# A change to a kernel

A Trainium2 kernel in raw Bass. Each change is traced through the code before it is run; then its result is given, and at the end why.

## The inputs

From the reference program:

~~~python
kernel_name = 'mk_decoder_postln_d4_seqx_r8_d1dc69'
~~~

The reference program's inputs, by name, type and shape:

~~~text
x: float32 [8, 128, 128]
ctx_1024: float32 [8, 128, 128]
mask_Bx1xSxS2_bk1: bool [8, 1, 128, 128]
L0_attn_Wk: float32 [128, 128]
L0_attn_Wv: float32 [128, 128]
L0_attn_Wr: float32 [128, 128]
L0_attn_time_decay: float32 [128]
L0_attn_time_first: float32 [128]
L0_xattn_gamma_media: float32 [128]
L0_xattn_beta_media: float32 [128]
L0_xattn_gamma_lat: float32 [128]
L0_xattn_beta_lat: float32 [128]
L0_xattn_Wq: float32 [128, 1024]
L0_xattn_bq: float32 [1024]
L0_xattn_Wkv: float32 [128, 2048]
L0_xattn_bkv: float32 [2048]
L0_xattn_Wo: float32 [1024, 128]
L0_xattn_bo: float32 [128]
L0_ffn_router_w: float32 [8, 128]
L0_ffn_w13: float32 [8, 128, 512]
L0_ffn_w2: float32 [8, 256, 128]
L1_attn_rot_w: float32 [3, 128]
L1_attn_scale: float32 [1]
L1_attn_bias: float32 []
L1_xattn_Wq: float32 [128, 128]
L1_xattn_bq: float32 [128]
L1_xattn_Wk: float32 [128, 128]
L1_xattn_bk: float32 [128]
L1_xattn_Wv: float32 [128, 128]
L1_xattn_bv: float32 [128]
L1_xattn_Wo: float32 [128, 128]
L1_xattn_bo: float32 [128]
L1_ffn_w_gate: float32 [384, 128]
L1_ffn_w_up: float32 [384, 128]
L1_ffn_w_down: float32 [128, 384]
L2_attn_mix_k: float32 [1, 1, 128]
L2_attn_mix_v: float32 [1, 1, 128]
L2_attn_mix_r: float32 [1, 1, 128]
L2_attn_W_key: float32 [128, 128]
L2_attn_W_value: float32 [128, 128]
L2_attn_W_receptance: float32 [128, 128]
L2_attn_W_output: float32 [128, 128]
L2_attn_time_decay: float32 [16]
L2_attn_time_first: float32 [16]
L2_xattn_wq: float32 [128, 128]
L2_xattn_bq: float32 [128]
L2_xattn_wk: float32 [128, 128]
L2_xattn_bk: float32 [128]
L2_xattn_wv: float32 [128, 128]
L2_xattn_bv: float32 [128]
L2_xattn_wo: float32 [128, 128]
L2_xattn_bo: float32 [128]
L2_ffn_ln1_w: float32 [128]
L2_ffn_ln2_w: float32 [128]
L2_ffn_wq: float32 [128, 128]
L2_ffn_wk: float32 [128, 64]
L2_ffn_wv: float32 [128, 64]
L2_ffn_wo: float32 [128, 128]
L2_ffn_router_w: float32 [128, 8]
L2_ffn_w_gate: float32 [8, 128, 448]
L2_ffn_w_up: float32 [8, 128, 448]
L2_ffn_w_down: float32 [8, 448, 128]
L3_attn_A_log: float32 [64]
L3_attn_WB: float32 [64, 128]
L3_attn_WC: float32 [128, 64]
L3_attn_D: float32 [128]
L3_attn_Wg: float32 [64, 128]
L3_attn_bg: float32 [64]
L3_attn_Wout: float32 [128, 128]
L3_attn_bout: float32 [128]
L3_attn_gamma: float32 [128]
L3_attn_beta: float32 [128]
L3_ffn_router_w: float32 [160, 128]
L3_ffn_expert_bias: float32 [160]
L3_ffn_w_gate: float32 [160, 64, 128]
L3_ffn_w_down: float32 [160, 128, 64]
L3_ffn_w_gate_shared: float32 [64, 128]
L3_ffn_w_down_shared: float32 [128, 64]
~~~

## The kernel

This version passes the check below. Parts that the changes do not touch are left out, as marked.

~~~python
from contextlib import ExitStack
import concourse.bass as bass
from concourse import mybir
F32 = mybir.dt.float32
F32R = mybir.dt.float32r
BF16 = mybir.dt.bfloat16
U8 = mybir.dt.uint8
U32 = mybir.dt.uint32
I32 = mybir.dt.int32
ALU = mybir.AluOpType
ACT = mybir.ActivationFunctionType
AX = mybir.AxisListType
P = 128
B = 8
T = B * P
HALF = T // 2
HB = B // 2
NH, HD = 16, 8
ROWG = 4
GH = NH // ROWG
XH = 8
E = 8
NE, TOPK = 160, 8
GROUPS, CHUNKS = 10, 8
SLOTS = 4
LEAD = 2
EPS = 1e-5
VAR_DOWN = 2.0 ** -64
NB = 2 * T // P + E - 1
ROUND = 1.5 * 2.0 ** 23
QMAX = 32767.0
NEG = -1e15
PACK = [
    ("center", P), ("mean", P), ("ident", P),
    ("l0_wk", P), ("l0_wr", P), ("l0_wv", P), ("l0_td", 1),
    ("x0_wq", XH * P), ("x0_wk", XH * P), ("x0_wv", XH * P), ("x0_wo", XH * P),
    ("x0_bq", XH), ("x0_bv", XH), ("x0_bo", 1), ("x0_gm", 1), ("x0_bm", 1), ("x0_gl", 1), ("x0_bl", 1),
    ("m0_router", E),
    ("l1_rc", 3), ("l1_rs", 3), ("l1_scale", 1), ("l1_bias", 1), ("swap", P),
    ("headmask", GH), ("x1_wq", P), ("x1_wk", P), ("x1_wv", P), ("x1_wo", P),
    ("x1_bq", 1), ("x1_bk", 1), ("x1_bv", 1), ("x1_bo", 1),
    ("f1_gate", 3 * P), ("f1_up", 3 * P), ("f1_down", 3 * P),
    ("l2_mk", 1), ("l2_mv", 1), ("l2_mr", 1), ("l2_td", 1), ("l2_tf", 1),
    ("l2_wk", P), ("l2_wv", P), ("l2_wr", P), ("l2_wo", P), ("l2_gather", 2 * P - NH), ("l2_spread", B * P), ("l2_tdh", 1), ("l2_tfh", 1),
# ... lines 45 to 51 stand in the diff
]
PACK_AT = {}
PACK_COLS = 0
for _name, _cols in PACK:
    PACK_AT[_name] = (PACK_COLS, _cols)
    PACK_COLS += _cols
PIECES = ["x0_wq", "m0_router", "headmask", "l2_mk", "f2_ln1", None]
PIECE_ENDS = [PACK_AT[n][0] if n else PACK_COLS for n in PIECES]
M0_CH, M0_ROWS = 2, 128
M2_HID, M2_CH, M2_ROWS = 448, 4, 112
M2_COLS = 2 * M2_HID + M2_CH * P
# ... lines 63 to 69 stand in the diff
RING = 1408
ARENA = 27792
PARTS = 9600
PARTS_COLS = 4 * RING + 6 * T + 4 * HALF
def program(nc, xT_in, ctxT_in, ctx_in, mask_in, pack_in, sel8_in, count_in, empty_in, caus_in, identb_in,
            m0_up_in, m0_down_in, m2_in, m3_in, out):
    ctx = ExitStack()
    slots_x = nc.dram_tensor("slots_x", (SLOT_ROWS, ROW), F32, kind="Internal").ap()
    slots_y = nc.dram_tensor("slots_y", (2 * T + SLOT_ROWS, P), F32, kind="Internal").ap()
    m3_comb = nc.dram_tensor("m3_comb", (NE, T), F32, kind="Internal").ap()
    with ctx:
        def sb(name, shape, dt=F32):
            return ctx.enter_context(nc.sbuf_tensor(name, shape, dt))
        sems = {}
        def S(name):
            if name not in sems:
                sems[name] = ctx.enter_context(nc.semaphore(name))
            return sems[name]
        ps = ctx.enter_context(nc.psum_tensor("ps", [P, 8, 512], F32))
        pack = sb("pack", [P, PACK_COLS])
        def W(name, lo=0, n=None):
            at, cols = PACK_AT[name]
            return pack[:, at + lo:at + (cols if n is None else lo + n)]
        xT = sb("xT", [P, T])
        ctxT = sb("ctxT", [P, T])
        ctx_tm = sb("ctx_tm", [P, T])
        mask8 = sb("mask8", [P, T], U8)
        maskb = sb("maskb", [P, T], BF16)
        caus = sb("caus", [P, P], BF16)
        identb = sb("identb", [P, P], BF16)
        sel8 = sb("sel8", [P, E * P], BF16)
        upto = sb("upto", [P, 2, P], BF16)
        hsum = sb("hsum", [P, T])
        sq = sb("sq", [P, T])
        rstd = sb("rstd", [P, T])
        small = sb("small", [P, 64])
        eps5 = small[:, 0:1]
        eps6 = small[:, 1:2]
        eps_down = small[:, 54:55]
# ... lines 109 to 113 left out
        with ExitStack() as overlaid:
            overlaid.enter_context(nc.sbuf_tensor("below_parts", [P, PARTS], F32))
            parts = overlaid.enter_context(nc.sbuf_tensor("parts", [P, PARTS_COLS], F32R))
        arena = sb("arena", [P, ARENA])
        def A(lo, *shape):
            n = 1
            for s in shape:
                n *= s
            v = arena[:, lo:lo + n]
            if len(shape) == 2:
                v = v.rearrange("p (a b) -> p a b", a=shape[0])
            elif len(shape) == 3:
                v = v.rearrange("p (a b c) -> p a b c", a=shape[0], b=shape[1])
            elif len(shape) == 4:
                v = v.rearrange("p (a b c d) -> p a b c d", a=shape[0], b=shape[1], c=shape[2])
            return v
# ... lines 130 to 136 left out
            def link(ins):
                count[0] += 1
                ins.then_inc(S(name), 1)
                eng.wait_ge(S(name), count[0])
# ... lines 141 to 243 left out
        m_lg = A(0, B, E)
        m_e = A(64, B, E)
        m_mx = A(128, B)
        m_top = A(192, B, E)
        m_left = A(256, B, E)
        m_w = A(1280, B, E)
        m_s = A(1344, B)
        m_z = A(1352, B)
        m_d = A(1360, B)
        m_parts = A(1408, B * P // 2).bitcast(BF16).rearrange("p (b c) -> p b c", b=B)
        m_wT = A(1920, T // 2).bitcast(BF16)
        m_sg = A(2432, 2, HALF)
        zeros = sb("zeros", [P, HALF], BF16)
        def parts_of(lo, n, cols):
            return parts[:, lo:lo + n * cols].rearrange("p (a b) -> p a b", a=n)
        m_wh, m_wl = parts_of(0, 2, RING), parts_of(2 * RING, 2, RING)
        m_xh, m_xl = parts[:, 4 * RING:4 * RING + T], parts[:, 4 * RING + T:4 * RING + 2 * T]
        m_xwh, m_xwl = parts_of(4 * RING + 2 * T, 2, T), parts_of(4 * RING + 4 * T, 2, T)
        m_hh, m_hl = parts_of(4 * RING + 6 * T, 2, HALF), parts_of(4 * RING + 6 * T + 2 * HALF, 2, HALF)
        m_x2 = A(8576, T)
        s_w = A(9600, E, M2_COLS)
        s_wflat = A(9600, E * M2_COLS)
        s_xs = A(20864, NB, ROW)
        s_to = A(20864, NB * ROW).bitcast(U32).rearrange("p (j c) -> p j c", j=NB)
        s_rows = A(23936, 2, B, ROW)
        s_dest = A(23936, 2 * B * ROW).bitcast(U32).rearrange("p (k b c) -> p k b c", k=2, b=B)
        s_yab = A(23936, 2, B, P)
        s_h = A(3456, 2, M2_HID)
        s_hT = A(4352, 2, HALF)
        s_xT = A(5376, 2, P)
        s_mask = A(5632, (B + 1) * E // 2).bitcast(BF16)
        s_v = A(5696, B, E)
        s_t = A(5760, B, E)
        s_mx = A(5824, B)
        s_sum = A(5832, B)
        s_nb = A(5840, E)
        s_end = A(5848, E)
        s_begin = A(5856, E)
        s_wk = A(5864, 2, B)
# ... lines 283 to 289 stand in the diff
        g_n = small[:, 14:17]
        g_n2 = small[:, 17:20]
        g_a = small[:, 20:21]
        g_b = small[:, 21:22]
        g_rot = A(19584, 3, P)
        g_t = A(19968, 3, P)
        g_q = A(20352, T)
        g_k = A(21376, T)
        g_v = A(22400, B, P)
        g_z = A(23424, B, P)
        g_pt = A(24448, B, P)
        g_av = A(25472, B, P)
        g_sq = A(26496, B, P)
        g_mx = A(27520, B)
        g_sm = A(27528, B)
        g_rc = A(27536, B)
        g_in = A(27544, B)
        q_w = A(25024, 36, 32)
        q_wT = A(26176, 9, P)
        q_ab = A(27328, 36)
        q_sc = A(27364, 36)
        q_inv = A(27400, 36)
        q_part = A(0, 2, 6)
        q_x = A(2432, T)
        q_up = A(3456, 3 * T)
        q_gate = A(6528, 3 * T)
        q_sig = A(9600, 3 * T)
        q_col = small[:, 24:29]
        q_s = small[:, 32:37]
        q_i = small[:, 40:45]
        ones1 = sb("ones1", [1, P])
        ones8 = sb("ones8", [P, GH, 4 * HD])
        q_top = sb("q_top", [1, 8])
        ones8_flat = ones8[:, :, :].rearrange("p a b -> p (a b)")
        r_prev = A(19584, B, P)
        r_ekv = A(19584, T)
        r_diff = A(20608, T)
        r_den = A(20608, P)
        r_k = A(21632, T)
        r_v = A(22656, T)
        r_r = A(23680, T)
        r_sig = r_r
        r_ek = A(24704, T)
        r_sa = A(25728, B, P + 1)
        r_sb = A(26760, P + 1)
        r_dec = small[:, 48:49]
        r_u = small[:, 49:50]
        r_e = small[:, 50:51]
        h_dec, h_u, h_e = small[:, 22:23], small[:, 23:24], small[:, 29:30]
        r_now = sb("r_now", [P, 2, P])
        s_sig = A(0, T)
        s_u = A(1024, T)
        s_st = A(2048, T)
        s_hn = A(4096, T)
        s_a = small[:, 51:52]
        d_r = A(0, T)
        d_s = A(1024, T)
        d_w = small[:, 52:53]
        d_e = small[:, 53:54]
        e_a = A(0, T)
        t_p = A(0, B, NE)
        t_rep = A(1280, B, NE)
        t_top = A(2560, B, TOPK)
        t_s = A(2624, B)
        t_w = A(2688, B, NE)
        t_scaled = A(3968, B, NE)
        t_rows = A(5248, T)
        t_last = A(6272, T)
        t_sg = A(23424, 2, HALF)
        t_sh = A(24448, T)
        t_c = A(0, SLOTS, T)
        def bankb(n):
            return ps[:, n, :].bitcast(BF16)
        CREDIT = {"a_pt": 1, "m_down": 1}
        def credited(eng, *names):
            for name in names:
                eng.sem_inc(S(name), CREDIT.get(name, 1))
        WAVES, UNITS = 2 * B, (E * 2 * M0_CH, NB)
        LEFT = {"a_kproj": 2, "a_qproj": 2, "a_q_ready": 2, "a_k_ready": 2, "a_kb0": GH, "a_kb1": GH, "a_vproj": 1, "a_v_ready": 1,
                "a_scores": WAVES, "a_mx": WAVES, "a_z": WAVES, "a_p": WAVES, "a_turned": WAVES,
                "a_pt": WAVES, "a_weighed": B, "a_rec": B, "a_oT": B, "a_rope_k": 0, "a_rope_q": 0,
                "m_logits": 1, "m_lg": 1, "m_e": 1, "m_pad": 1, "m_parts": (3, 4), "m_wturned": 1, "m_wT": 1, "m_spread": (2 * E, NB), "m_xw": (2 * E, NB),
                "m_xwh": (2 * E, NB), "m_xwl": (2 * E, NB),
                "m_xh": 2, "m_xl": 2, "m_wh": (2 * E, 2), "m_split": (E, 1),
                "m_gate": UNITS, "m_silu": UNITS, "m_up": UNITS, "m_hid": UNITS, "m_hh": UNITS, "m_hl": UNITS, "m_down": (UNITS[0] - 2, 0),
                "m_load0": (16 * E, 64), "m_load1": (16 * E, 16), **{f"m_c{slot}": (0, 16) for slot in range(SLOTS)}}
        RUN = {"x1": ("a", 0), "x2": ("a", 1), "f2": ("a", 2), "slots": ("a", 3), "m0": ("m", 0), "m2": ("m", 1), "m3": ("m", 2)}
        def R(t, name):
            return S(RUN[t][0] + name)
        def waits(eng, t):
            kind, run = RUN[t]
            def before(name):
                left = LEFT[kind + name]
                return sum(left[0:run]) if isinstance(left, tuple) else run * left
            return lambda name, v: eng.wait_ge(S(kind + name), v + before(name) + CREDIT.get(kind + name, 0))
        def credited_once(eng, t, *names):
            if RUN[t][1] == 0:
                credited(eng, *(RUN[t][0] + name for name in names))
        def narrow_keys_tensor(pe, t):
            piece(pe, t + "_wk")
            pe.wait_ge(S("ctx_loaded"), 16)
            for p in range(2):
                nc.tensor.matmul(bank(6 + p), W(t + "_wk"), half(ctxT, p), start=True, stop=True).then_inc(R(t, "_kproj"), 1)
        def narrow_values_tensor(pe, t, src, first):
            for b in range(B):
                ins = nc.tensor.matmul(ps[:, first + b // HB, (b % HB) * P:(b % HB + 1) * P], src[:, b * P:(b + 1) * P], W(t + "_wv"),
                                       start=True, stop=True, skip_group_check=True)
            ins.then_inc(R(t, "_vproj"), 1)
        def narrow_tensor(pe, t, qsrc, rope, mask, wo, done="y_ready"):
            wait = waits(pe, t)
            mm = nc.tensor.matmul
            if rope:
                for p in range(2):
                    pe.wait_ge(S("f2_h"), p + 1)
                    for first, names, signal in ((4, ("_wk", "_wkr"), "_kproj"), (0, ("_wq", "_wqr"), "_qproj")):
                        for k, name in enumerate(names):
                            ins = mm(bank(first + 2 * k + p), W(t + name), half(qsrc, p), start=True, stop=True)
                        ins.then_inc(R(t, signal), 1)
                wait("_rope_k", 4)
                narrow_values_tensor(pe, t, qsrc, 6)
            else:
                for p in range(2):
                    mm(bank(2 + p), W(t + "_wq"), half(qsrc, p), start=True, stop=True).then_inc(R(t, "_qproj"), 1)
            def scores(b, v):
                for r in range(2 * v, 2 * v + 2):
# ... lines 415 to 417 left out
                for r in range(2 * v, 2 * v + 2):
                    at = slice(32 * r, 32 * r + 32)
                    ins = mm(bank(r), a_q[at, b * P:(b + 1) * P], a_kb[at, :, b * P:(b + 1) * P],
# ... lines 421 to 428 left out
            def weigh(b):
# ... lines 430 to 432 left out
                for n in range(GH):
                    for r in range(ROWG):
                        at = (b * NH + r * GH + n) * 4 * HD - n * HD
                        mm(ps[32 * r:32 * r + 32, 6 + b % 2, 0:P], a_vflat[:, at:at + 4 * HD], a_pt[:, b % 2, r * GH + n, :],
# ... lines 437 to 512 left out
        def narrow_rope_vector(dve, t):
            wait = waits(dve, t)
            for p in range(2):
                for k, (first, proj, part) in enumerate(((4, "_kproj", "_rope_k"), (0, "_qproj", "_rope_q"))):
                    wait(proj, p + 1)
                    for m, tab in enumerate(("cos", "sin")):
# ... lines 519 to 526 left out
        def narrow_vector(dve, t, meanwhile=None):
            wait = waits(dve, t)
            def maxima(v, w):
                wait("_scores", w + 1)
                sc = ps[:, 2 * v:2 * v + 2, :].rearrange("p a (g k) -> p (a g) k", g=4)
                nc.vector.tensor_reduce(a_mx[:, v], sc, AX.X, ALU.max).then_inc(R(t, "_mx"), 1)
# ... lines 533 to 557 left out
        def input_high(act, t, src, ready):
            for p in range(2):
                ready(p)
                nc.scalar.activation(half(m_xh, p), half(src, p), ACT.Copy).then_inc(R(t, "_xh"), 1)
        def input_low(eng, engine, t, src):
            for p in range(2):
                waits(eng, t)("_xh", p + 1)
                engine.tensor_tensor(half(m_xl, p), half(src, p), half(m_xh, p), ALU.subtract).then_inc(R(t, "_xl"), 1)
        def split_weights(pool, t, slot, areas, count):
            for rows, cols in areas:
                ins = nc.gpsimd.tensor_tensor(m_wh[0:rows, slot, cols], ring[0:rows, slot, cols],
# ... lines 569 to 571 left out
            for rows, cols in areas:
                ins = nc.gpsimd.tensor_tensor(m_wl[0:rows, slot, cols], ring[0:rows, slot, cols], m_wh[0:rows, slot, cols], ALU.subtract)
            ins.then_inc(R(t, "_split"), 1)
# ... lines 575 to 594 left out
        def route_vector(dve, t, zterm, link):
# ... lines 596 to 598 left out
            link(V.tensor_reduce(m_mx, lg, AX.X, ALU.max))
# ... lines 600 to 609 left out
            if zterm:
                link(V.tensor_reduce(m_z, m_e, AX.X, ALU.add))
            link(V.scalar_tensor_tensor(out=m_w, in0=m_left, scalar=1.0, in1=m_e, op0=ALU.is_equal, op1=ALU.mult))
            link(V.tensor_reduce(m_s, m_w, AX.X, ALU.add))
# ... lines 614 to 626 left out
            V.tensor_copy(m_wT, bankb(3)).then_inc(R(t, "_wT"), 1)
        def spread_bank(e, p):
            return 6 if isinstance(e, int) and e == 0 and p == 1 else 7
        def mix_tensor(pe, t, CH, ROWS):
# ... lines 631 to 640 left out
            def weights(slot, at, n, rows=P):
                return m_wh[0:rows, slot, at:at + n], m_wl[0:rows, slot, at:at + n]
            def gate(e, slot, u, n):
                c, p = u // 2, u % 2
                if u == 0:
                    wait("_split", e + 1)
                if not isinstance(n, int) or n >= 1:
                    wait("_silu", n)
                mm3(ps[0:ROWS, 2, :], *weights(slot, c * ROWS, ROWS), half(m_xh, p), half(m_xl, p), True, True).then_inc(R(t, "_gate"), 1)
# ... lines 650 to 679 left out
            wait("_wT", 1)
# ... lines 681 to 767 left out
            split(1, 1)
            with pool.Fori(1, E // 2) as i:
                for slot in range(2):
                    waits(pool, t)("_down", UPE * (2 * i + slot - 1))
                    split(2 * i + slot, slot)
        def mix_load(sp, t, up_in, down_in, CH, ROWS):
            def load(e, slot):
                sp.dma_start(ring[:, slot, 0:2 * CH * ROWS], up_in[bass.ds(e, 1), :, :].rearrange("e p n -> p (e n)")).then_inc(R(t, f"_load{slot}"), 16)
                sp.dma_start(ring[0:ROWS, slot, 2 * CH * ROWS:2 * CH * ROWS + CH * P],
                             down_in[bass.ds(e, 1), :, :].rearrange("e p n -> p (e n)")).then_inc(R(t, f"_load{slot}"), 16)
            load(0, 0)
            load(1, 1)
            with sp.Fori(1, E // 2) as i:
                for slot in range(2):
                    waits(sp, t)("_split", 2 * i + slot - 1)
                    load(2 * i + slot, slot)
        def sorted_load(sp):
            sp.dma_start(slots_x, empty_in).then_inc(R("m2", "_load1"), 16)
            sp.wait_ge(S("f2_attn"), 2)
            for e in range(0, E, 2):
                sp.dma_start(s_w[:, e:e + 2, :], m2_in[e:e + 2].rearrange("e p n -> p e n")).then_inc(R("m2", "_load0"), 16)
            sp.wait_ge(S("s_scattered"), 16 * 2 * B)
            for n in range(len(LOADS) - 1):
                lo, hi = LOADS[n], LOADS[n + 1]
                sp.dma_start(s_xs[:, lo:hi, :], slots_x[1 + P * lo:1 + P * hi, :].rearrange("(j s) c -> s j c", s=P)).then_inc(R("m2", f"_c{n}"), 16)
        def sorted_tables(sp):
            sp.wait_ge(S("s_out"), 16 * NB)
            for p in range(2):
                for k in range(2):
                    lo = T * k + HALF * p
                    sp.dma_start(s_yab[:, k, HB * p:HB * (p + 1), :],
                                 slots_y[lo:lo + HALF, :].rearrange("(b t) f -> t b f", t=P)).then_inc(R("slots", ("_z", "_p")[p]), 16)
        def sorted_gpsimd(pool):
            pool.wait_ge(S("f2_attn"), 2)
            nc.gpsimd.iota(s_dest[:, :, :, P], [[T, 2], [P, B]], channel_multiplier=1).then_inc(R("m2", "_split"), 1)
            waits(pool, "m2")("_split", 1)
            waits(pool, "m2")("_load1", 16)
            waits(pool, "m2")("_parts", 4)
            waits(pool, "m2")("_xh", 2)
            for k in range(2):
                for b in range(B):
                    nc.gpsimd.indirect_dma_start(slots_x, bass.IndirectOffsetOnAxis(ap=s_idx[:, k, b:b + 1], axis=0),
                                                 s_rows[:, k, b, :], None).then_inc(S("s_scattered"), 16)
            for j in range(NB):
                waits(pool, "m2")("_xwh", j + 1)
                nc.gpsimd.indirect_dma_start(slots_y, bass.IndirectOffsetOnAxis(ap=s_to[:, j, P:P + 1], axis=0),
                                             s_xs[:, j, 0:P], None).then_inc(S("s_out"), 16)
        def sorted_tensor(pe):
            mm = nc.tensor.matmul
            for b in range(B):
                ins = mm(ps[:, 2, b * E:(b + 1) * E], m_x2[:, b * P:(b + 1) * P], W("m2_router"), start=True, stop=True, skip_group_check=True)
            ins.then_inc(R("m2", "_logits"), 1)
            for p in range(2):
                for b in range(HB * p, HB * (p + 1)):
                    ins = nc.tensor.transpose(ps[:, 4 + p, (b % HB) * P:(b % HB + 1) * P], m_x2[:, b * P:(b + 1) * P], ident)
                ins.then_inc(R("m2", "_xl"), 1)
            fill(14, 6)
            waits(pe, "m2")("_wh", 2)
            mm(ps[:, 3, 0:(B + 1) * E], upto[:, 0, :], s_mask[:, :], start=True, stop=False, skip_group_check=True)
            for k in range(1, B + 1):
# ... lines 828 to 834 stand in the diff
                if j in LOADS:
                    waits(pe, "m2")(f"_c{LOADS.index(j)}", 16)
                nc.tensor.transpose(ps[:, 4, 0:P], s_xs[:, j, 0:P], ident).then_inc(R("m2", "_xwl"), 1)
            def gate_up(j):
                for k, (name, freed) in enumerate((("_gate", "_silu"), ("_up", "_hid"))):
                    if j >= 2:
                        waits(pe, "m2")(freed, j - 1)
                    mm(ps[:, 2 * k + j % 2, 0:M2_HID], s_xT[:, j % 2, :], s_wflat[:, bass.ds(at[j] + k * M2_HID, M2_HID)],
                       start=True, stop=True).then_inc(R("m2", name), 1)
            def turn_h(j):
                waits(pe, "m2")("_hid", j + 1)
                if j >= 2:
                    waits(pe, "m2")("_hl", j - 1)
                for c in range(M2_CH):
                    ins = nc.tensor.transpose(ps[0:M2_ROWS, 5 + j % 2, c * P:(c + 1) * P], s_h[:, j % 2, c * M2_ROWS:(c + 1) * M2_ROWS], ident)
                ins.then_inc(R("m2", "_hh"), 1)
            def down(j):
                waits(pe, "m2")("_hl", j + 1)
                if j >= 1:
                    waits(pe, "m2")("_xwh", j)
                for c in range(M2_CH):
                    ins = mm(ps[:, 7, 0:P], s_hT[0:M2_ROWS, j % 2, c * P:(c + 1) * P],
                             s_wflat[0:M2_ROWS, bass.ds(at[j] + 2 * M2_HID + c * P, P)], start=(c == 0), stop=(c == M2_CH - 1))
                ins.then_inc(R("m2", "_xw"), 1)
            turn_x(0)
            for j in range(NB + 2):
                if j < NB:
                    waits(pe, "m2")("_spread", j + 1)
                    if j + 1 < NB:
                        turn_x(j + 1)
                    gate_up(j)
                if 1 <= j <= NB:
                    turn_h(j - 1)
                if j >= 2:
                    down(j - 2)
            fill(FILL_TABLE, 6)
            waits(pe, "m2")("_pad", 1)
            for p in range(2):
                waits(pe, "slots")(("_z", "_p")[p], 32)
                for b in range(HB * p, HB * (p + 1)):
                    for k in range(2):
                        ins = mm(ps[:, p, (b % HB) * P:(b % HB + 1) * P], s_yab[:, k, b, :], s_diag[k][:, b, :], start=(k == 0), stop=(k == 1),
                                 skip_group_check=True)
                ins.then_inc(S("y_ready"), 1)
        def sorted_scalar(act):
            waits(act, "m2")("_lg", 1)
            nc.scalar.activation(m_e[:, :, :], m_lg[:, :, :], ACT.Exp).then_inc(R("m2", "_e"), 1)
            for p in range(2):
                waits(act, "m2")("_xl", p + 1)
                for k in range(2):
                    nc.scalar.activation(s_rows[:, k, HB * p:HB * (p + 1), 0:P], bank(4 + p).rearrange("p (b c) -> p b c", b=HB),
                                         ACT.Copy).then_inc(R("m2", "_parts"), 1)
            nc.scalar.preload_act_table(ACT.Silu)
            def take_x(j):
                waits(act, "m2")("_xwl", j + 1)
                if j >= 2:
                    waits(act, "m2")("_up", j - 1)
                nc.scalar.activation(s_xT[:, j % 2, :], ps[:, 4, 0:P], ACT.Copy).then_inc(R("m2", "_spread"), 1)
            def silu(j):
                waits(act, "m2")("_gate", j + 1)
                if j >= 2:
                    waits(act, "m2")("_hid", j - 1)
                nc.scalar.activation(m_sg[:, j % 2, 0:M2_HID], ps[:, j % 2, 0:M2_HID], ACT.Silu).then_inc(R("m2", "_silu"), 1)
            def take_y(j):
                waits(act, "m2")("_xw", j + 1)
                nc.scalar.activation(s_xs[:, j, 0:P], ps[:, 7, 0:P], ACT.Copy).then_inc(R("m2", "_xwh"), 1)
            take_x(0)
            for j in range(NB + 2):
                if j + 1 < NB:
                    take_x(j + 1)
                if j < NB:
                    silu(j)
                if j >= 2:
                    take_y(j - 2)
            log_tables()
# ... lines 910 to 915 stand in the diff
            V.tensor_tensor(m_lg, lg, m_mx.unsqueeze(2).to_broadcast([P, B, E]), ALU.subtract).then_inc(R("m2", "_lg"), 1)
            waits(dve, "m2")("_lg", 1)
            for b in range(B):
                ins = V.max(m_top[:, b, :], m_lg[:, b, :])
            link(ins)
            link(V.memset(m_top[:, :, 2:E], 2.0))
            for b in range(B):
                ins = V.match_replace(m_left[:, b, :], m_top[:, b, :], m_lg[:, b, :], 1.0)
            link(ins)
            V.tensor_scalar(s_mask[:, 0:B * E], m_left.rearrange("p b e -> p (b e)"), 1.0, None, ALU.is_equal).then_inc(R("m2", "_wh"), 1)
            waits(dve, "m2")("_e", 1)
            link(V.scalar_tensor_tensor(out=m_w, in0=m_left, scalar=1.0, in1=m_e, op0=ALU.is_equal, op1=ALU.mult))
            link(V.tensor_reduce(m_s, m_w, AX.X, ALU.add))
            link(V.reciprocal(m_d, m_s))
            link(V.tensor_tensor(m_w, m_w, m_d.unsqueeze(2).to_broadcast([P, B, E]), ALU.mult))
            chosen = s_mask[:, 0:B * E].rearrange("p (b e) -> p b e", b=B)
            waits(dve, "m2")("_wh", 2)
            waits(dve, "m2")("_wturned", 1)
            link(V.tensor_scalar(s_nb, ps[:, 3, B * E:(B + 1) * E], P / 2 - 0.5, 1.0 / P, ALU.add, ALU.mult))
            link(V.tensor_scalar(s_nb, s_nb, ROUND, ROUND, ALU.add, ALU.subtract))
            link(V.tensor_tensor_scan(s_end, ones8[:, 0, 0:1].to_broadcast([P, E]), s_nb, 0.0, ALU.mult, ALU.add))
            link(V.tensor_tensor(s_begin, s_end, s_nb, ALU.subtract))
            link(V.scalar_tensor_tensor(out=s_v, in0=s_begin.unsqueeze(1).to_broadcast([P, B, E]), scalar=float(P),
                                        in1=ps[:, 3, 0:B * E].rearrange("p (b e) -> p b e", b=B), op0=ALU.mult, op1=ALU.add))
            link(V.tensor_tensor(s_v, s_v, chosen, ALU.mult))
            link(V.tensor_reduce(s_mx, s_v, AX.X, ALU.max))
            link(V.tensor_reduce(s_sum, s_v, AX.X, ALU.add))
            V.tensor_copy(s_idx[:, 1, :], s_mx).then_inc(R("m2", "_xh"), 1)
            V.tensor_tensor(s_idx[:, 0, :], s_sum, s_mx, ALU.subtract).then_inc(R("m2", "_xh"), 1)
# ... lines 945 to 951 stand in the diff
                link(V.tensor_tensor(taken, taken, m_w, ALU.mult))
                link(V.tensor_reduce(s_wk[:, k, :], taken, AX.X, ALU.add))
            for k in range(2):
                for b in range(B):
                    ins = V.tensor_scalar(s_diag[k][:, b, :], ident, s_wk[:, k, b:b + 1], None, ALU.mult)
            ins.then_inc(R("m2", "_pad"), 1)
            def hidden(j):
                waits(dve, "m2")("_silu", j + 1)
                waits(dve, "m2")("_up", j + 1)
                if j >= 2:
                    waits(dve, "m2")("_hh", j - 1)
                V.tensor_tensor(s_h[:, j % 2, :], m_sg[:, j % 2, 0:M2_HID], ps[:, 2 + j % 2, 0:M2_HID], ALU.mult).then_inc(R("m2", "_hid"), 1)
            def take_h(j):
                waits(dve, "m2")("_hh", j + 1)
                if j >= 2:
                    waits(dve, "m2")("_xw", j - 1)
                V.tensor_copy(s_hT[0:M2_ROWS, j % 2, :], ps[0:M2_ROWS, 5 + j % 2, :]).then_inc(R("m2", "_hl"), 1)
            for j in range(NB + 1):
                if j < NB:
                    hidden(j)
                if j >= 1:
                    take_h(j - 1)
        SCALE8 = HD ** -0.5
        @block.sync
        def _(sp):
            def load_piece(n):
                lo = PIECE_ENDS[n - 1] if n else 0
                sp.dma_start(pack[:, lo:PIECE_ENDS[n]], pack_in[:, lo:PIECE_ENDS[n]]).then_inc(S(f"pack_{n}"), 16)
            sp.dma_start(xT[:, :], xT_in).then_inc(S("x_loaded"), 16)
            load_piece(0)
            sp.dma_start(ctxT[:, :], ctxT_in).then_inc(S("ctx_loaded"), 16)
            load_piece(1)
            sp.dma_start(identb[:, :], identb_in).then_inc(S("consts"), 16)
            sp.dma_start(sel8[:, :], sel8_in).then_inc(S("consts"), 16)
            sp.dma_start(caus[:, :], caus_in).then_inc(S("consts"), 16)
            sp.dma_start(upto[:, :, :].rearrange("p a k -> p (a k)"), count_in).then_inc(S("consts"), 16)
            load_piece(2)
            sp.dma_start(mask8[:, :], mask_in).then_inc(S("mask_loaded"), 16)
            for n in range(3, len(PIECES)):
# ... lines 991 to 993 left out
            waits(sp, "m0")("_split", E)
# ... lines 995 to 997 left out
            def next_load(n, slot):
                waits(sp, "m3")("_split", n - 1)
# ... lines 1000 to 1012 left out
            waits(sp, "m3")("_wT", 2)
# ... lines 1014 to 1035 left out
        def _(pe):
# ... lines 1037 to 1271 left out
            narrow_tensor(pe, "f2", f_h, True, caus, W("f2_wo"), "f2_attn")
# ... lines 1273 to 1323 left out
            def weights(j, at):
                at += (j % 4) * 2 * P
                return m_wh[:, j // 4, at:at + P], m_wl[:, j // 4, at:at + P]
            def gate(i, j, p, n):
                if j % 4 == 0 and p == 0:
                    wait("_split", 2 * i + j // 4 + 1)
                if not isinstance(n, int) or n >= 2:
                    wait("_hid", n - 1)
                mm3(bank(2 + p), *weights(j, 0), half(m_xh, p), half(m_xl, p), True, True).then_inc(R("m3", "_gate"), 1)
# ... lines 1333 to 1361 left out
            wait("_wT", 1)
# ... lines 1363 to 1555 left out
        def _(dve):
# ... lines 1557 to 1565 left out
            def center_rows(w, dst):
                total = wsum[0:w.shape[0], 0:w.shape[1]]
                link(V.tensor_reduce(total, w, AX.X, ALU.add))
# ... lines 1569 to 1606 left out
            def x_maxima(v, w):
                dve.wait_ge(S("x0_scores"), w + 1)
                V.tensor_reduce(x_nm[:, v], ps[:, 2 * v:2 * v + 2, :].rearrange("p a (h k) -> p (a h) k", h=2), AX.X, ALU.max,
# ... lines 1610 to 1664 left out
            for p in range(2):
# ... lines 1666 to 1669 left out
                link(V.tensor_reduce(mx, z, AX.X, ALU.max))
                V.tensor_tensor(z, z, mx.unsqueeze(2).to_broadcast([P, HB, P]), ALU.subtract).then_inc(S("l1_z"), 1)
            for p in range(2):
                dve.wait_ge(S("l1_e"), p + 1)
                link(V.tensor_reduce(g_sm[:, HB * p:HB * (p + 1)], g_z[:, HB * p:HB * (p + 1), :], AX.X, ALU.add))
                link(V.reciprocal(g_rc[:, HB * p:HB * (p + 1)], g_sm[:, HB * p:HB * (p + 1)]))
            for p in range(2):
# ... lines 1677 to 1682 left out
                link(V.tensor_reduce(g_in[:, HB * p:HB * (p + 1)], s2, AX.X, ALU.add))
# ... lines 1684 to 1695 left out
            def four_bits(b):
                at = PACK_AT["f1_gate"][0]
                wts = pack[:, at:at + 9 * P].rearrange("p (a k) -> p a k", k=32)
                if b == 0:
                    link(V.tensor_reduce(q_ab, wts, AX.X, ALU.max, apply_absolute_value=True))
# ... lines 1701 to 1721 left out
            def over_partitions(n):
                dve.wait_ge(S("f1_colT"), n + 1)
                V.tensor_reduce(q_top[:, n:n + 1], ps[0:1, 2 if n else 0, 0:P], AX.X, ALU.max).then_inc(S("f1_top"), 1)
# ... lines 1725 to 1729 left out
            def largest(n, src):
                return V.tensor_reduce(q_col[:, n:n + 1], src, AX.X, ALU.max, apply_absolute_value=True)
# ... lines 1732 to 1739 left out
            for k, buf in enumerate((q_up, q_gate)):
                for n in range(6):
                    dve.wait_ge(S("f1_up_gate"), 6 * k + n + 1)
                    ins = V.tensor_reduce(q_part[:, k, n:n + 1], buf[:, n * HALF:(n + 1) * HALF], AX.X, ALU.max, apply_absolute_value=True)
# ... lines 1744 to 1853 left out
            link(V.tensor_reduce(t_s, t_top, AX.X, ALU.add))
# ... lines 1855 to 1866 left out
            V.tensor_copy(half(t_rows, 1), bank(5)).then_inc(R("m3", "_wT"), 1)
            V.tensor_copy(half(t_last, 1)[0:NE - P, :], ps[0:NE - P, 7, :]).then_inc(R("m3", "_wT"), 1)
# ... lines 1869 to 1891 left out
            waits(dve, "m3")("_wT", 2)
# ... lines 1893 to 1958 left out
def _pack(i):
    import numpy as np
    f = np.float32
    def rows(w):
        out = np.zeros((P, w.shape[1]), f)
        out[0:w.shape[0]] = w
        return out
    def col(v):
        return rows(v.reshape(-1, 1))
    def doubled(w):
        return np.repeat(w.reshape(P, 8, HD), 2, axis=1).reshape(P, P)
    def swapped(w):
        return w.reshape(P, NH, 2, HD // 2)[:, :, ::-1, :].reshape(P, P)
    by_head = lambda w: w.reshape(P, XH, P)
    turned = lambda w: by_head(w).transpose(2, 1, 0).reshape(P, XH * P)
    n = np.arange(P)
    swap = np.zeros((P, P), f)
    swap[n[0::2], n[1::2]] = 1
    swap[n[1::2], n[0::2]] = -1
    inv_freq = (1.0 / np.power(f(10000.0), np.arange(0, HD, 2, dtype=f) / f(HD), dtype=f)).astype(f)
    ang = np.arange(P, dtype=f)[:, None] * inv_freq[None, :]
    cos = np.tile(np.concatenate([np.cos(ang), np.cos(ang)], 1).T, (NH, 1))
    sin = np.tile(np.concatenate([-np.sin(ang), np.sin(ang)], 1).T, (NH, 1))
    kv = i["L0_xattn_Wkv"]
    rot = i["L1_attn_rot_w"].reshape(3, P // 2, 2)
    natural = lambda w: w.reshape(3, P, P).transpose(1, 0, 2).reshape(P, 3 * P)
    wk2, wv2 = doubled(i["L2_ffn_wk"]), doubled(i["L2_ffn_wv"])
    parts = {
        "center": np.eye(P, dtype=f) - f(1 / P), "mean": np.full((P, P), 1 / P, f), "ident": np.eye(P, dtype=f),
        "l0_wk": i["L0_attn_Wk"].T, "l0_wr": i["L0_attn_Wr"].T, "l0_wv": i["L0_attn_Wv"].T, "l0_td": col(i["L0_attn_time_decay"]),
        "x0_wq": turned(i["L0_xattn_Wq"]), "x0_wk": turned(kv[:, :XH * P]), "x0_wv": turned(kv[:, XH * P:]),
        "x0_wo": i["L0_xattn_Wo"].reshape(XH, P, P).transpose(1, 0, 2).reshape(P, XH * P),
        "x0_bq": i["L0_xattn_bq"].reshape(XH, P).T, "x0_bv": i["L0_xattn_bkv"][XH * P:].reshape(XH, P).T,
        "x0_bo": col(i["L0_xattn_bo"]), "x0_gm": col(i["L0_xattn_gamma_media"]), "x0_bm": col(i["L0_xattn_beta_media"]),
        "x0_gl": col(i["L0_xattn_gamma_lat"]), "x0_bl": col(i["L0_xattn_beta_lat"]),
        "m0_router": i["L0_ffn_router_w"].T,
        "l1_rc": np.repeat(rot[:, :, 0], 2, axis=1).T, "l1_rs": np.repeat(rot[:, :, 1], 2, axis=1).T,
        "l1_scale": np.broadcast_to(i["L1_attn_scale"].reshape(1, 1), (P, 1)),
        "l1_bias": np.broadcast_to(i["L1_attn_bias"].reshape(1, 1), (P, 1)), "swap": swap,
        "headmask": (n[:, None] // HD % GH == n[None, 0:GH]).astype(f),
        "x1_wq": i["L1_xattn_Wq"], "x1_wk": i["L1_xattn_Wk"], "x1_wv": i["L1_xattn_Wv"], "x1_wo": i["L1_xattn_Wo"],
        "x1_bq": col(i["L1_xattn_bq"]), "x1_bk": col(i["L1_xattn_bk"]), "x1_bv": col(i["L1_xattn_bv"]), "x1_bo": col(i["L1_xattn_bo"]),
        "f1_gate": natural(i["L1_ffn_w_gate"]), "f1_up": natural(i["L1_ffn_w_up"]), "f1_down": i["L1_ffn_w_down"],
        "l2_mk": col(i["L2_attn_mix_k"]), "l2_mv": col(i["L2_attn_mix_v"]), "l2_mr": col(i["L2_attn_mix_r"]),
        "l2_td": col(np.repeat(i["L2_attn_time_decay"], HD)), "l2_tf": col(np.repeat(i["L2_attn_time_first"], HD)),
        "l2_wk": i["L2_attn_W_key"].T, "l2_wv": i["L2_attn_W_value"].T, "l2_wr": i["L2_attn_W_receptance"].T, "l2_wo": i["L2_attn_W_output"].T,
        "l2_gather": (P - NH + n[:, None] // HD == np.arange(2 * P - NH)[None, :]).astype(f),
        "l2_spread": (n[:, None] == np.arange(B * P)[None, :] // HD).astype(f),
        "l2_tdh": col(np.tile(i["L2_attn_time_decay"], B)), "l2_tfh": col(np.tile(i["L2_attn_time_first"], B)),
        "x2_wq": i["L2_xattn_wq"].T, "x2_wk": i["L2_xattn_wk"].T, "x2_wv": i["L2_xattn_wv"].T, "x2_wo": i["L2_xattn_wo"].T,
        "x2_bq": col(i["L2_xattn_bq"]), "x2_bk": col(i["L2_xattn_bk"]), "x2_bv": col(i["L2_xattn_bv"]), "x2_bo": col(i["L2_xattn_bo"]),
# ... lines 2010 to 2016 stand in the diff
        "m3_router": i["L3_ffn_router_w"].T, "m3_sgate": i["L3_ffn_w_gate_shared"].T, "m3_sdown": rows(i["L3_ffn_w_down_shared"].T),
        "m3_lead": (n[:, None] == np.arange(LEAD * P)[None, :] // (P // 2)).astype(f),
        "m3_bias": np.broadcast_to(i["L3_ffn_expert_bias"].reshape(1, NE), (P, NE)),
    }
    return np.concatenate([np.asarray(parts[name], f).reshape(P, cols) for name, cols in PACK], axis=1)
def kernel(**inputs):
    import ml_dtypes
    import numpy as np
    import concourse.bacc as bacc
    from concourse.bass_utils import run_bass_kernel_spmd
    i = {k: np.asarray(v) for k, v in inputs.items()}
    bf = ml_dtypes.bfloat16
    feature_major = lambda a: np.ascontiguousarray(a.transpose(2, 0, 1).reshape(P, T))
    token_major = lambda a: np.ascontiguousarray(a.transpose(1, 0, 2).reshape(P, T))
    sel8 = np.zeros((P, E, P), np.float32)
    for e in range(E):
        sel8[3 * e:3 * e + 3, e, :] = 1
    pairs = np.arange(NE // 2).reshape(GROUPS, CHUNKS)
    gate = i["L3_ffn_w_gate"].reshape(NE // 2, P, P).transpose(0, 2, 1)
    down = i["L3_ffn_w_down"].transpose(0, 2, 1).reshape(NE // 2, P, P)
    m3 = np.stack([gate[pairs], down[pairs]], axis=2).reshape(2 * GROUPS, 4, 2, P, P)
    m3 = m3.transpose(0, 3, 1, 2, 4).reshape(2 * GROUPS, P, 1024)
    down2 = i["L2_ffn_w_down"].reshape(E, M2_CH, M2_ROWS, P).transpose(0, 2, 1, 3).reshape(E, M2_ROWS, M2_CH * P)
    down2 = np.concatenate([down2, np.zeros((E, P - M2_ROWS, M2_CH * P), np.float32)], axis=1)
    m2 = np.concatenate([i["L2_ffn_w_gate"], i["L2_ffn_w_up"], down2], axis=2)
    upto = np.stack([np.triu(np.ones((P, P))), np.ones((P, P))], axis=1)
    empty = np.zeros((SLOT_ROWS, ROW), np.float32)
    empty[:, P] = (2 * T + np.arange(SLOT_ROWS)).astype(np.int32).view(np.float32)
    w13, w2 = i["L0_ffn_w13"], i["L0_ffn_w2"]
    chunked = lambda w, ch, rows: w.reshape(E, ch, rows, P).transpose(0, 2, 1, 3).reshape(E, rows, ch * P)
    arrays = {
        "xT_in": feature_major(i["x"]), "ctxT_in": feature_major(i["ctx_1024"]), "ctx_in": token_major(i["ctx_1024"]),
        "mask_in": i["mask_Bx1xSxS2_bk1"].reshape(B, P, P).transpose(1, 0, 2).reshape(P, T),
        "pack_in": _pack(i),
        "sel8_in": sel8.reshape(P, E * P).astype(bf), "count_in": upto.reshape(P, 2 * P).astype(bf), "empty_in": empty,
        "caus_in": np.where(np.tril(np.ones((P, P), bool)), 0.0, -1e30).astype(bf), "identb_in": np.eye(P).astype(bf),
        "m0_up_in": w13, "m0_down_in": chunked(w2, M0_CH, M0_ROWS),
        "m2_in": m2,
        "m3_in": m3,
# ... lines 2056 to 2058 left out
    for name, a in arrays.items():
        arrays[name] = a = np.ascontiguousarray(a)
        args.append(nc.dram_tensor(name, a.shape, mybir.dt.from_np(a.dtype), kind="ExternalInput").ap())
# ... lines 2062 to 2064 left out
    return np.ascontiguousarray(r.results[0]["out"].reshape(P, B, P).transpose(1, 2, 0))
~~~

## The check

Each version is built for the chip and then run in the instruction-level simulator with its race detector on. The run must end, and the outputs must be finite and agree with the reference within bounds. A version can fail by a data race, a semaphore race, a deadlock, NaN or inf, wrong values, a read of memory that it has not written, or a refusal by the build. The simulator fills memory that was never written with NaN and refuses most reads of bytes that still belong to an earlier tile.

## Change 1, to the kernel above

~~~diff
--- before.py
+++ after.py
@@ -45,7 +45,7 @@
     ("x2_wq", P), ("x2_wk", P), ("x2_wv", P), ("x2_wo", P),
     ("x2_bq", 1), ("x2_bk", 1), ("x2_bv", 1), ("x2_bo", 1),
     ("f2_ln1", 1), ("f2_ln2", 1), ("f2_wq", P), ("f2_wqr", P), ("f2_wk", P), ("f2_wkr", P),
-    ("f2_wv", P), ("f2_wo", P), ("m2_router", E), ("m2_block", NB), ("cos", P), ("sin", P),
+    ("f2_wv", P), ("f2_wo", P), ("m2_router", E), ("m2_block", NB), ("m2_octal", NB), ("cos", P), ("sin", P),
     ("l3_alog", 1), ("l3_bg", 1), ("l3_d", 1), ("l3_bout", 1), ("l3_gamma", 1), ("l3_beta", 1),
     ("l3_wb", 64), ("l3_wg", 64), ("l3_wc", P), ("l3_wout", P),
     ("m3_router", NE), ("m3_sgate", 64), ("m3_sdown", P), ("m3_bias", NE), ("m3_lead", LEAD * P),
@@ -63,7 +63,7 @@
 ROW = P + 1
 SLOT_ROWS = 16 * (NB * P // 16 + 1)
 LOADS = (0, 1, 4, 12, NB)
-FILL_SCATTER, FILL_TABLE = 70, 30
+FILL_SCATTER, FILL_TABLE = 17, 28
 LAYERS = 12
 FOLDED = (0, 1, 4, 5, 6, 7, 9, 10)
 SUMMED = (2, 3, 8, 11)
@@ -283,7 +283,8 @@
         s_idx = A(5880, 2 * B).bitcast(U32).rearrange("p (k b) -> p k b", k=2)
         s_cmp = A(5896, NB, E)
         s_cnt = A(6080, NB)
-        s_off = A(6104, NB).bitcast(I32)
+        s_packed = A(6104, 24)
+        s_off = A(6128, 3).bitcast(I32)
         s_diag = (A(6528, B, P), A(8576, B, P))
         g_c = small[:, 8:11]
         g_s = small[:, 11:14]
@@ -828,7 +829,9 @@
                 ins = mm(ps[:, 3, k * E:(B + 1) * E], upto[:, 1, :], s_mask[:, 0:(B + 1 - k) * E], start=False, stop=(k == B), skip_group_check=True)
             ins.then_inc(R("m2", "_wturned"), 1)
             waits(pe, "m2")("_wT", 1)
-            at = [pe.value_load(s_off[0:1, j:j + 1], min_val=0, max_val=(E - 1) * M2_COLS) for j in range(NB)]
+            octals = [pe.value_load(s_off[0:1, n:n + 1], min_val=0, max_val=2 ** 24 - 1) for n in range(3)]
+            at = [octals[j // 8] // 8 ** (j % 8) % 8 * M2_COLS for j in range(NB)]
+            pe.wait_ge(S("s_scattered"), 16 * 13)
             fill(FILL_SCATTER, 6)
             waits(pe, "m2")("_load0", 16 * E // 2)
             def turn_x(j):
@@ -910,6 +913,7 @@
         def sorted_vector(dve, link):
             V = nc.vector
             V.memset(s_mask[:, B * E:(B + 1) * E], 0.0).then_inc(R("m2", "_wh"), 1)
+            link(V.memset(s_packed[0:1], 0.0))
             waits(dve, "m2")("_logits", 1)
             lg = ps[:, 2, 0:B * E].rearrange("p (b e) -> p b e", b=B)
             link(V.tensor_reduce(m_mx, lg, AX.X, ALU.max))
@@ -945,7 +949,8 @@
             link(V.tensor_tensor(s_cmp[0:1], s_end[0:1].unsqueeze(1).to_broadcast([1, NB, E]),
                                  W("m2_block")[0:1, :].unsqueeze(2).to_broadcast([1, NB, E]), ALU.is_le))
             link(V.tensor_reduce(s_cnt[0:1], s_cmp[0:1], AX.X, ALU.add))
-            V.tensor_scalar(s_off[0:1], s_cnt[0:1], E - 1.0, float(M2_COLS), ALU.min, ALU.mult).then_inc(R("m2", "_wT"), 1)
+            link(V.scalar_tensor_tensor(out=s_packed[0:1, 0:NB], in0=s_cnt[0:1], scalar=E - 1.0, in1=W("m2_octal")[0:1, :], op0=ALU.min, op1=ALU.mult))
+            V.tensor_reduce(s_off[0:1], s_packed[0:1].rearrange("p (n k) -> p n k", n=3), AX.X, ALU.add).then_inc(R("m2", "_wT"), 1)
             link(V.tensor_tensor(s_t, s_v, s_mx.unsqueeze(2).to_broadcast([P, B, E]), ALU.is_equal))
             link(V.tensor_tensor(s_v, chosen, s_t, ALU.subtract))
             for k, taken in ((1, s_t), (0, s_v)):
@@ -2010,7 +2015,8 @@
         "f2_ln1": col(i["L2_ffn_ln1_w"]), "f2_ln2": col(i["L2_ffn_ln2_w"]),
         "f2_wq": i["L2_ffn_wq"], "f2_wqr": swapped(i["L2_ffn_wq"]),
         "f2_wk": wk2, "f2_wkr": swapped(wk2), "f2_wv": wv2, "f2_wo": i["L2_ffn_wo"],
-        "m2_router": i["L2_ffn_router_w"], "m2_block": np.broadcast_to(np.arange(NB, dtype=f).reshape(1, NB), (P, NB)), "cos": cos, "sin": sin,
+        "m2_router": i["L2_ffn_router_w"], "m2_block": np.broadcast_to(np.arange(NB, dtype=f).reshape(1, NB), (P, NB)),
+        "m2_octal": np.broadcast_to((f(8) ** (np.arange(NB) % 8)).astype(f).reshape(1, NB), (P, NB)), "cos": cos, "sin": sin,
         "l3_alog": col(i["L3_attn_A_log"]), "l3_bg": col(i["L3_attn_bg"]), "l3_d": col(i["L3_attn_D"]), "l3_bout": col(i["L3_attn_bout"]),
         "l3_gamma": col(i["L3_attn_gamma"]), "l3_beta": col(i["L3_attn_beta"]),
         "l3_wb": i["L3_attn_WB"].T, "l3_wg": i["L3_attn_Wg"].T, "l3_wc": rows(i["L3_attn_WC"].T), "l3_wout": i["L3_attn_Wout"].T,
~~~

### Trace

1. Hunks, in order.
 - `PACK` gains `("m2_octal", NB)`, NB = 2*1024/128 + 8 - 1 = 23 columns, before `cos`.
 - `FILL_SCATTER, FILL_TABLE` go from 70, 30 to 17, 28.
 - `s_off` (23 words at arena 6104) becomes `s_packed = A(6104, 24)` and `s_off = A(6128, 3)` as int32.
 - TensorE: 23 `value_load`s become 3, offsets become expressions, and `pe.wait_ge(S("s_scattered"), 16 * 13)` is added.
 - VectorE: `link(V.memset(s_packed[0:1], 0.0))` is added.
 - VectorE: one `tensor_scalar` becomes a linked `scalar_tensor_tensor` and a `tensor_reduce` that carries `_wT`.
 - `_pack`: supplies `m2_octal` as 8 ** (j % 8), float32.

2. Pack layout. Do later names and DMA pieces still line up? `PACK_AT` and `PIECE_ENDS` are computed from `PACK`. The dictionary entry has shape (128, 23), matching `reshape(P, cols)`. `m2_octal` lies after `m2_block` and after `f2_ln1`, so it is in the last piece, the same one that brings `m2_block` and `m2_router`. VectorE already reads `m2_block` in an instruction before the new read, and the two lie in one piece. The line that waits for the piece is not printed, but one semaphore `pack_5` covers both. SBUF growth is 92 bytes per partition, which is small.

3. Arena. `s_cnt = A(6080, 23)` ends at 6103. `s_packed` covers 6104..6127, `s_off` 6128..6130. `s_diag[0]` starts at 6528. `s_h`, `s_hT` and `s_xT` end at 5632, and `s_idx` covers 5880..5895, `s_cmp` 5896..6079. Nothing of this phase overlaps.

4. Does the early memset hit a buffer of the preceding f2 phase? It comes before `waits(dve, "m2")("_logits", 1)`. Its neighbour, `V.memset(s_mask[:, B * E:(B + 1) * E], 0.0)`, writes around 5664 at the same point, but that does not prove 6104 is free. The f2 buffers are in left-out lines, so no fault can be shown here. The memset is linked, so its completion precedes every later VectorE instruction, including the write into `s_packed[0:1, 0:NB]`.

5. Values. For j = 0 the packed word is min(cnt, 7) * 1; for j = 7 it is at most 7 * 8^7; for j = 16..22 the weights are 8^0..8^6. Element 23 stays 0 from the memset, so the 3 x 8 view reads no unwritten byte. Each sum is at most 8^8 - 1 = 2^24 - 1. All products and partial sums are integers below 2^24, which the Trainium skill's VectorE page gives as the range in which fp32 computing is exact. Conversion to int32 yields the right integer. At min = E - 1 = 7 the digit fits three bits.

6. Operands. `s_cnt[0:1]`, `W("m2_octal")[0:1, :]` and the output are all [1, 23] and start on partition 0, so both SBUF inputs share a quadrant. The first new instruction is linked before the reduction reads it. The reduction writes a 4-byte integer; whether the builder's low-precision check objects to an int32 output of an add is not shown in the code. It is not a 2-byte accumulator, and the values are exact, so this stays a small build risk.

7. TensorE offsets. `waits(pe, "m2")("_wT", 1)` precedes the three loads, and the reduction carries that increment. For j = 0: octals[0] // 1 % 8 * 1408. For j = 9: octals[1] // 8 % 8 * 1408. For j = 22: octals[2] // 8^6 % 8 * 1408. M2_COLS = 896 + 512 = 1408, so the largest offset is 9856, as before. The last down slice is 9856 + 896 + 384 + 128 = 11264 = E * M2_COLS, in bounds. Lowering of // and % is left to the expression machinery; both divisors are powers of two.

8. Deadlock on the new wait? The scatters wait for `_split`, `_load1`, `_parts` 4 and `_xh` 2. `_parts` needs the TensorE transposes, issued earlier. `_xh` needs `_wturned`, also issued earlier on TensorE. `_load1` is a plain DMA of `empty_in`. None needs anything after the new wait, and 208 is below the total of 256. No cycle.

9. Which increments meet the new wait? The producer is `for k in range(2): for b in range(B): nc.gpsimd.indirect_dma_start(slots_x, ...).then_inc(S("s_scattered"), 16)`. Sixteen DMAs are issued with no wait between them and all raise one semaphore. The first DMA contributes 16, the 13th could bring it to 208, the 16th to 256. The DMA page of the Trainium skill says that DMAs on one queue are not ordered in completion, and that when several in flight share a semaphore, later ones' engine increments can fill an earlier wait's count. So 208 can be met by DMAs 0..12, or by 0..11 plus parts of 12..15, or with another one missing.

10. Does anything make that harmless to the check? The data dependence is nil: TensorE next runs `fill(FILL_SCATTER, 6)`, waits for `_load0`, and for `s_xs` it waits for `_c0`..`_c3`, whose loads on the sync queue wait for the complete 256. So values are safe. But a wait met by differing increments is itself the ambiguity the race detector looks for.

11. How do the other DMA waits look? `s_scattered` on the sync engine is waited at 16 * 2 * B = 256, the total. `s_out` is waited at 16 * NB, the total. `_load0` is waited at 64, all four loads. The four loads of `s_xs` use four semaphores `_c{n}`, pack pieces use `pack_{n}`, and the two table halves use `_z` and `_p`. Every printed wait is for a complete set of outstanding increments. The new 208 is the only partial count over unordered DMAs in flight. Nothing printed orders DMA 12 ahead of DMA 13, so the suspicion stands.

12. Fill counts. 17 and 28 replace 70 and 30. `fill` itself is left out, but both calls keep the same bank argument and the result of filling is not consumed by a printed line. The semaphores around them do not depend on the count.

13. Weighing. The packing, the arena, bounds and deadlock all close. The int32 reduction is a lesser build risk. The strongest fault is the partial wait `16 * 13` on `s_scattered`, met by unordered DMA increments. The forecast is a semaphore race, with a pass possible if the simulator treats the one software queue as ordered.

Verdict before the run: it fails with a semaphore race (chance of passing: 40 in 100).

### Result

The version was refused by the build.

~~~text
ValueError: Not accumulating in float32! This might be a precision bug. Fix or silence `with nc.allow_low_precision(reason=...):`
  line 2069, in kernel: program(nc, *args)
  line 1560, in program: @block.vector
  line 1833, in _: sorted_vector(dve, link)
  line 953, in sorted_vector: V.tensor_reduce(s_off[0:1], s_packed[0:1].rearrange("p (n k) -> p n k", n=3), AX.X, ALU.add).then_inc(R("m2", "_wT"), 1)
~~~

## Trying a fix

Step 6 named this build risk. The refused line 953 is the `tensor_reduce` with `ALU.add` whose output `s_off` is bitcast to `I32`. The repair sums in float32 and converts afterwards; `s_cnt` is dead by then, so its first three words can hold the sums.

~~~diff
--- before.py
+++ after.py
@@ -951,5 +951,6 @@
             link(V.tensor_reduce(s_cnt[0:1], s_cmp[0:1], AX.X, ALU.add))
             link(V.scalar_tensor_tensor(out=s_packed[0:1, 0:NB], in0=s_cnt[0:1], scalar=E - 1.0, in1=W("m2_octal")[0:1, :], op0=ALU.min, op1=ALU.mult))
-            V.tensor_reduce(s_off[0:1], s_packed[0:1].rearrange("p (n k) -> p n k", n=3), AX.X, ALU.add).then_inc(R("m2", "_wT"), 1)
+            link(V.tensor_reduce(s_cnt[0:1, 0:3], s_packed[0:1].rearrange("p (n k) -> p n k", n=3), AX.X, ALU.add))
+            V.tensor_copy(s_off[0:1], s_cnt[0:1, 0:3]).then_inc(R("m2", "_wT"), 1)
             link(V.tensor_tensor(s_t, s_v, s_mx.unsqueeze(2).to_broadcast([P, B, E]), ALU.is_equal))
             link(V.tensor_tensor(s_v, chosen, s_t, ALU.subtract))
~~~

The addition now writes float32, and its sums stay at or below 2^24 - 1, so the copy into int32 is exact. Both links order the reuse of `s_cnt`, and `_wT` still rises once, after `s_off` is written. The main remaining risk is the untouched `16 * 13` wait on `s_scattered`, which the build error hid; left-out lines and the lowering of the offset expressions add a little more. Chance of passing: 60 in 100.

The patched version failed with a semaphore race.

~~~text
SemaphoreRace: PE (I-3112) waits for semaphore $115 s_scattered >= 208, which can be met by Pool (I-8602) (incremented it to 16), Pool (I-8605) (incremented it to 32), Pool (I-8608) (incremented it to 48), Pool (I-8611) (incremented it to 64), Pool (I-8614) (incremented it to 80), Pool (I-8617) (incremented it to 96), Pool (I-8620) (incremented it to 112), Pool (I-8623) (incremented it to 128), Pool (I-8626) (incremented it to 144), Pool (I-8629) (incremented it to 160), Pool (I-8632) (incremented it to 176), Pool (I-8635) (incremented it to 192), Pool (I-8638) (incremented it to 208) and also by Pool (I-8611) (incremented it to 64), Pool (I-8614) (incremented it to 80), Pool (I-8617) (incremented it to 96), Pool (I-8620) (incremented it to 112), Pool (I-8623) (incremented it to 128), Pool (I-8626) (incremented it to 144), Pool (I-8629) (incremented it to 160), Pool (I-8632) (incremented it to 176), Pool (I-8635) (incremented it to 192), Pool (I-8638) (incremented it to 208), Pool (I-8641) (incremented it to 224), Pool (I-8644) (incremented it to 240), Pool (I-8647) (incremented it t
~~~

### A second try, on top of the first

The first fault is gone: the build finished, and the fault it hid shows, the one of steps 9 and 11. PE I-3112 is the added `pe.wait_ge(S("s_scattered"), 16 * 13)`. The message's first set is the first thirteen Pool scatters, I-8602 to I-8638, reaching 208. Its second set starts at the fourth, I-8611; it is cut inside I-8647, which by the spacing of three is the sixteenth, so it too holds thirteen. The last three increments are ordered neither after the wait nor after the counted ones, since the scatters are issued without waits between them. The repair counts every increment in flight: `16 * 2 * B`, as the sync engine's wait does. That keeps TensorE's pacing by the scatters, without a second semaphore for the last three.

~~~diff
--- before.py
+++ after.py
@@ -832,5 +832,5 @@
             octals = [pe.value_load(s_off[0:1, n:n + 1], min_val=0, max_val=2 ** 24 - 1) for n in range(3)]
             at = [octals[j // 8] // 8 ** (j % 8) % 8 * M2_COLS for j in range(NB)]
-            pe.wait_ge(S("s_scattered"), 16 * 13)
+            pe.wait_ge(S("s_scattered"), 16 * 2 * B)
             fill(FILL_SCATTER, 6)
             waits(pe, "m2")("_load0", 16 * E // 2)
~~~

Sixteen increments of 16 make exactly 256, so only the complete set meets the wait and no uncounted increment is left. The scatters need TensorE's transposes and `_wturned`, both issued before the wait, so it should close no cycle. Left are wrong values from the decoded offsets, or a clash in the arena or of the early memset with left-out buffers; neither is suggested by the printed lines. Chance of passing: 88 in 100.

The patched version passed the check.

The run confirms both repairs together under the check (not on a chip); the memset, the packing and the fill counts were not tested alone. The float32 sum cures the refusal. The wait for 256 removes the ambiguity but adds more order than the pacing needs: `fill(FILL_SCATTER, 6)` loses its possible overlap with the last three scatters. A separate semaphore for the first thirteen, with the sync engine waiting on both, would keep it.

## Why change 1 failed

Two rules decide. The build accepts an add reduction only with a float32 output, unless `nc.allow_low_precision` covers it. The old line also wrote int32, but through `V.tensor_scalar` with `ALU.min, ALU.mult`, which accumulates nothing. The size of the sums plays no part: each is at most 8^8 - 1 = 16777215, exact in fp32.

The second fault is the partial wait. A DMA's increment that a wait does not count is safe only when it is ordered after the wait or after the increments that the wait counted. Completions of DMAs in flight give neither order, as the Trainium skill's page on DMA has it. Before the change the printed wait on `s_scattered` was the sync engine's, for the whole 256, which leaves no increment uncounted.

On a chip. The build refuses this version, so no program exists and nothing reaches a chip.

The trace in hindsight. Step 6 held the first cause and let it go: "It is not a 2-byte accumulator, and the values are exact, so this stays a small build risk." It weighed width and exactness, while the check looks at the output's dtype, here `bitcast(I32)` under `ALU.add`.

Steps 9 to 11 were right about the wait `16 * 13`: once the build finished, the race detector refused it. The mistake was in step 13, which ranked a fault of the run above one that the build meets first. Its allowance that one software queue might count as ordered did not hold either.

To carry over. When a change turns an elementwise write into an add reduction, check the output's dtype: an int32 output is refused as not accumulating in float32, even where every sum is exact, unless `nc.allow_low_precision` covers it. Reduce into float32 and convert in a separate, ordered copy. A wait for part of the DMAs on one semaphore is a second fault where the uncounted ones are ordered neither after the wait nor after the counted ones: wait for the complete count, give that part its own semaphore, or order the rest after the wait.
